# A change to a kernel

A Trainium2 kernel in raw Bass. Each change is traced through the code before it is run; then its result is given, and at the end why.

## The inputs

The reference program's inputs, by name, type and shape:

~~~text
x: float32 [1, 2048, 256]
ctx_768: float32 [1, 1601, 192]
g_xattn: float32 [1]
g_ffn: float32 [1]
L0_xattn_Wq: float32 [256, 256]
L0_xattn_bq: float32 [256]
L0_xattn_Wk: float32 [256, 192]
L0_xattn_bk: float32 [256]
L0_xattn_Wv: float32 [256, 192]
L0_xattn_bv: float32 [256]
L0_xattn_Wo: float32 [256, 256]
L0_xattn_bo: float32 [256]
L0_ffn_clip_x: float32 [1]
L0_ffn_clip_down: float32 [1]
L0_ffn_w_gate: float32 [704, 256]
L0_ffn_w_up: float32 [704, 256]
L0_ffn_w_down: float32 [256, 704]
~~~

## The kernel

This version passes the check below. Parts that the changes do not touch are left out, as marked.

~~~python
from contextlib import ExitStack
import numpy as np
import concourse.bass as bass
from concourse import mybir
F32 = mybir.dt.float32
BF16 = mybir.dt.bfloat16
ALU = mybir.AluOpType
ACT = mybir.ActivationFunctionType
AX = mybir.AxisListType
I32 = mybir.dt.int32
RMAX = bass.bass_isa.ReduceOp.max
P = 128
NQ, D = 2048, 256
NK, DC = 1601, 192
HEADS, HD = 16, 16
SCALE = 1.0 / float(np.sqrt(HD))
FF = 704
EPS = 1e-5
QMAX = 127.0
MAGIC = 1.5 * 2.0 ** 23
TOK = NQ // P
QB = 512
NB = NQ // QB
GH = 4
NG = HEADS // GH
KT = -(-NK // P)
KLAST = NK - (KT - 1) * P
TERMS = 6
SHIFT = TERMS * HD
QROWS = SHIFT + 3
K_PART = [2, 1, 0, 1, 0, 0]
Q_RUNS = [3, 2, 1]
PSLOTS = 4
ROOT_GUESS = 1597463007.0
WARM, WARM_LOAD, WARM_X, WARM_H = 14, 54, 44, 48
LAG = 2
PRING = 4
HALVES = D // P
CC = DC // 2
KCH = [(0, 401), (401, 400), (801, 400), (1201, 400)]
IT = -(-FF // P)
ILAST = FF - (IT - 1) * P
QT = QB // P
TILES = GH * QT
MAIN = NK // 512
TAIL0 = MAIN * 512
CHUNKS = [([i], r) for i in range(TILES) for r in range(MAIN)]
CHUNKS += [(list(range(a, b)), MAIN) for a, b in ((0, 6), (6, 11), (11, TILES))]
NCH = len(CHUNKS)
EARLY = 24
SOON = 7
MXR, SCR = 4, 3
def chunk_plan():
    plan = []
    for s in range(KT):
        who, s, n, total, first = (1, s, SOON, NCH - EARLY, EARLY) if s < SOON else (2, s - SOON, KT - SOON, EARLY, 0)
        plan.append([(who, first + c) for c in range(total * s // n, total * (s + 1) // n)])
    return plan
PLAN = chunk_plan()
def extra_plan():
    plan = {}
    for t in range(12):
        plan.setdefault((2, SOON + t) if t < KT - SOON else (3, t - KT + SOON), []).append(("o", t))
    for k in range(8 + 6):
        plan.setdefault((3, 4 + 8 * k // 14), []).append(("w", k))
    plan[3, 11].append(("d", 0))
    plan[3, KT - 1] = [("p", q) for q in range(4)]
    return plan
EXTRA = extra_plan()
EXTRAS = [e for at in sorted(EXTRA) for e in EXTRA[at]]
LASTP = EXTRAS.index(("p", 0))
def score_bank(g, i):
    return (i + g) % SCR
def score_back(g, i):
    return {0: 1, 1: 4, 2: 4}.get(i, SCR) if g == 0 else SCR
def rows(kt):
    return P if kt < KT - 1 else KLAST
def irows(i):
    return P if i < IT - 1 else ILAST
def build(nc, x, ctxT, WqT, WkT, WvT, WoP, bq, bk, bv, bo, wg, wu, wd, g_x, g_f, clip_x, clip_d, out):
    with ExitStack() as ctx:
        sb = lambda name, shape, dt=F32: ctx.enter_context(nc.sbuf_tensor(name, shape, dt))
        sem = lambda name: ctx.enter_context(nc.semaphore(name))
        x_sb = sb("x_sb", [P, TOK, D])
        KSf = sb("KSf", [P, HEADS * NK // 2])
        KS = KSf[:, :].bitcast(BF16).rearrange("p (h n) -> p h n", h=HEADS)
        QS = sb("QS", [P, NG, GH, QB], BF16)
        V = sb("V", [P, KT, HEADS, 2 * HD])
        probs = sb("probs", [P, PRING, GH, QB])
        big = sb("big", [P, 4 * NQ])
        OT = big[:, 0:2 * NQ].rearrange("p (a n) -> p a n", a=2)
        OdT = big[:, 2 * NQ:2 * NQ + 2 * QB].rearrange("p (a n) -> p a n", a=2)
        xn = sb("xn", [P, TOK, D])
        ident = sb("ident", [P, P])
        identb = sb("identb", [P, P], BF16)
# ... lines 96 to 98 left out
        bk_sb = sb("bk_sb", [P, HALVES])
        mx = sb("mx", [P, 2, TILES, MAIN + 1])
        hmx = sb("hmx", [P, 32])
        nm = sb("nm", [P, 32])
        nmT = sb("nmT", [P, 32])
        nmr = sb("nmr", [P, 32])
        nparts = sb("nparts", [P, 3, 32], BF16)
        U = sb("U", [P, 2, QB])
        UT = sb("UT", [P, QB])
        rs = sb("rs", [P, QB // 32])
        R = sb("R", [P, QB])
        stats = sb("stats", [P, TOK, 6])
        mv = sb("mv", [P, TOK, 2])
        std = sb("std", [P, TOK])
        root = sb("root", [P, 3, TOK])
        far = sb("far", [P, 3, TOK])
        rstd = sb("rstd", [P, TOK])
        eps_sb = sb("eps_sb", [P, 1])
        magic = sb("magic", [P, 1])
        unmagic = sb("unmagic", [P, 1])
        scal = sb("scal", [P, 24])
        w_f = xn[:, 0:IT, :]
        wint = xn[:].rearrange("p t d -> p (t d)")[:, IT * D:IT * D + 3 * IT * D // 2].bitcast(BF16).rearrange(
            "p (w i d) -> p w i d", w=3, i=IT)
        wsc = sb("wsc", [P, 3, IT])
        winv = sb("winv", [P, 3, IT])
        PS = ctx.enter_context(nc.psum_tensor("PS", [P, 8, 512], F32))
        pw = probs[:].rearrange("p a b n -> p (a b n)")
        pf = pw[:, 0:2048].rearrange("p (s n) -> p s n", s=PSLOTS)
        pres = pw[:, 2048:4096].rearrange("p (s n) -> p s n", s=PSLOTS)
        parts = pw[:, 4096:7168].bitcast(BF16).rearrange("p (s k n) -> p s k n", s=PSLOTS, k=3)
        wq_sb = pw[:, 7168:7680].rearrange("p (a m) -> p a m", a=HALVES)
        wka, wkb = pw[0:CC, 7680:7936], pw[0:CC, 7936:8192]
        ctxa, ctxb = big[0:CC, 4096:4096 + NK], big[0:CC + 1, 5700:5700 + NK]
        wva, wvb = big[0:CC, 7302:7558], big[0:CC + 1, 7558:7814]
        ctxx = V[:].rearrange("p a b c -> p (a b c)")
        xn2 = lambda n: (big[:, 4 * NQ - 12 * D + 4 * D * n:4 * NQ - 8 * D + 4 * D * n].rearrange("p (t d) -> p t d", t=4) if n < 3
                         else xn[:, 12:16, :])
        xnT = OT
        hid = KSf[:, 0:IT * NQ].rearrange("p (i n) -> p i n", i=IT)
# ... lines 139 to 142 left out
        wdT = qs[:, 2 * HALVES * FF:2 * HALVES * FF + IT * D].rearrange("p (i d) -> p i d", i=IT)
        qsf = qs[:, 2 * HALVES * FF + IT * D:3 * GH * QB].bitcast(F32)
        hq = big[:, 0:IT * NQ // 2].bitcast(BF16).rearrange("p (i n) -> p i n", i=IT)
        upb = ctxx[:, 4 * QB:8 * QB].rearrange("p (r n) -> p r n", r=4)
        silu = ctxx[:, 0:4 * QB].rearrange("p (r n) -> p r n", r=4)
        diag = qsf[:, 0:D].rearrange("p (a n) -> p a n", a=2)
        ones = qsf[:, D:D + P]
        wrow = qsf[:, D + P:2 * D + P]
        (TGX, TGF, CX, CD, AMAX, AALL, SX, INVX, HMAX, HALL, SH, INVH, SIGX, SIGD, EX, ED, DUMMY) = range(17)
        col = lambda c: scal[:, c:c + 1]
        q_scr = nc.dram_tensor("q_scr", [HEADS, 3, HD, NQ], BF16, kind="Internal").ap()
        k_scr = nc.dram_tensor("k_scr", [3, HEADS, HD, NK], BF16, kind="Internal").ap()
        m_scr = nc.dram_tensor("m_scr", [3, GH * QB], BF16, kind="Internal").ap()
        x_in = [sem(f"x_in{i}") for i in range(4)]
        ctx_in, wk_in, wq_in, bq_in, wv_in = (sem("ctx_in"), sem("wk_in"), sem("wq_in"), sem("bq_in"), sem("wv_in"))
        wo_in, small_in = (sem("wo_in"), sem("small_in"))
        consts = sem("consts")
        stat_ch, st2, far_ch, u_ch, nm_ch = (sem("stat_ch"), sem("st2"), sem("far_ch"), sem("u_ch"), sem("nm_ch"))
        var_ready, std_ready, rstd_ready, xn_ready = (sem("var_ready"), sem("std_ready"), sem("rstd_ready"), sem("xn_ready"))
        mm_done, evac = (sem("mm_done"), sem("evac"))
        parts_out = [sem(f"parts_out{i}") for i in range(PSLOTS)]
        res_done, mid_cast, parts_done = (sem("res_done"), sem("mid_cast"), sem("parts_done"))
        k_in = [sem(f"k_in{i}") for i in range(NG)]
        q_in = [sem(f"q_in{i}") for i in range(NG)]
        ones_in = sem("ones_in")
        mx_scores, mx_reduced, nparts_ready, m_out, shift_in = (sem("mx_scores"), sem("mx_reduced"), sem("nparts_ready"), sem("m_out"), sem("shift_in"))
        scores, exp_done, probs_free = (sem("scores"), sem("exp_done"), sem("probs_free"))
        u_ready, r_ready, u_free, odd_moved, odd_free = (sem("u_ready"), sem("r_ready"), sem("u_free"), sem("odd_moved"), sem("odd_free"))
        tanh_ready, sig_ready, bias_ch, bias_done = (sem("tanh_ready"), sem("sig_ready"), sem("bias_ch"), sem("bias_done"))
        wload, wmax, wq_ch, wint_ready, diag_ready = (sem("wload"), sem("wmax"), sem("wq_ch"), sem("wint_ready"), sem("diag_ready"))
        extra_mm, extra_done = (sem("extra_mm"), sem("extra_done"))
        o_mm, x2_ready, var2, std2, xn2_ready = (sem("o_mm"), sem("x2_ready"), sem("var2"), sem("std2"), sem("xn2_ready"))
        scales_ready = sem("scales_ready")
        amax_ready, amax_all, sc_ready, f_u, f_xq = (sem("amax_ready"), sem("amax_all"), sem("sc_ready"), sem("f_u"), sem("f_xq"))
        tr_mm, turned_act, turned_dve = (sem("tr_mm"), sem("turned_act"), sem("turned_dve"))
        gu_mm, silu_ready, up_ready, h_pool, h_ready = (sem("gu_mm"), sem("silu_ready"), sem("up_ready"), sem("h_pool"), sem("h_ready"))
        table_in = sem("table_in")
        hmax_ready, hmax_all, sch_ready, hu_ready, hp_ready = (sem("hmax_ready"), sem("hmax_all"), sem("sch_ready"), sem("hu_ready"), sem("hp_ready"))
        hl_ready, hq_ready = (sem("hl_ready"), sem("hq_ready"))
        d_mm, y_tmp, y_ready, y_last, stored = (sem("d_mm"), sem("y_tmp"), sem("y_ready"), sem("y_last"), sem("stored"))
        START = [("k", 0, 0), ("t", 0, 0), ("t", 1, 0), ("k", 0, 1), ("q", 0, 0), ("k", 0, 2), ("k", 0, 3)]
        FIRST = len(START)
        LATER = [("q", 1, 0)] + [("k", 1, c) for c in range(4)]
        for n in range(1, NB):
            LATER += [("t", 0, n), ("t", 1, n), ("q", 0, n), ("q", 1, n)]
        VALUES = [("v", kt, 0) for kt in range(KT)]
        START += LATER + VALUES
        SB = 4
        HOST = 5
        at = {e: i for i, e in enumerate(START)}
        PARTED = [e for e in START if e[0] in "kq"]
# ... lines 194 to 196 left out
        LENT, LOWERED = 3, 2
        OWN = 2
        POOLED = [k for k in range(NB * IT - 2) if k % 3 != 2]
        pooled = lambda k: sum(i <= k for i in POOLED)
        direct = lambda k: k + 1 - pooled(k)
        def tile_read(eng, k):
            if k in POOLED:
                eng.wait_ge(up_ready, pooled(k))
            else:
                eng.wait_ge(h_ready, direct(k))
        def tile_formed(eng, k):
            if k in POOLED:
                eng.wait_ge(h_pool, pooled(k))
            else:
                eng.wait_ge(h_ready, direct(k))
# ... lines 212 to 214 left out
        def _(sp):
            for n in range(4):
                if n == 1:
                    sp.dma_start(ctxa[:, :], ctxT[0:CC, :]).then_inc(ctx_in, 16)
                    sp.dma_start(ctxb[0:CC, :], ctxT[CC:DC, :]).then_inc(ctx_in, 16)
                    sp.dma_start(wq_sb[:, :, :], WqT.rearrange("(a p) m -> p a m", p=P)).then_inc(wq_in, 16)
                sp.dma_start(x_sb[:, 4 * n:4 * n + 4, :], x[512 * n:512 * n + 512, :].rearrange("(t p) d -> p t d", p=P)).then_inc(x_in[n], 16)
            sp.dma_start(wva[:, :], WvT[0:CC, :]).then_inc(wv_in, 16)
            sp.dma_start(wvb[0:CC, :], WvT[CC:DC, :]).then_inc(wv_in, 16)
# ... lines 224 to 228 left out
            sp.wait_ge(consts, 5)
            sp.dma_start(KS[SHIFT:QROWS, 1:HEADS, :], KS[SHIFT:QROWS, 0:1, :].to_broadcast([3, HEADS - 1, NK])).then_inc(ones_in, 16)
            def parts_to_dram(i, ps=range(3)):
                kind, m, c = PARTED[i]
                w = width(PARTED[i])
                if kind == "k":
                    if 2 in ps:
                        sp.wait_ge(parts_done, i + 1)
                        dst = k_scr.rearrange("s h d n -> (h d) s n")[P * m:P * m + P, :, KCH[c][0]:KCH[c][0] + w]
                        sp.dma_start(dst, parts[:, i % PSLOTS, :, 0:w]).then_inc(parts_out[i % PSLOTS], 16)
                    return
                for p in ps:
                    sp.wait_ge((evac, mid_cast, parts_done)[p], (at[PARTED[i]] if p == 0 else i) + 1)
                    sp.dma_start(q_scr[8 * m:8 * m + 8, p, :, QB * c:QB * c + w], parts[:, i % PSLOTS, p, 0:w]).then_inc(parts_out[i % PSLOTS], 16)
            def all_in_dram(n, first=0):
                for r in range(PSLOTS):
                    last = max([i for i in range(first, n) if i % PSLOTS == r], default=None)
                    if last is not None:
                        sp.wait_ge(parts_out[r], stored_by(r, last + 1))
            def load_k(g):
                for t in range(TERMS):
                    sp.dma_start(KS[HD * t:HD * t + HD, GH * g:GH * g + GH, :],
                                 k_scr[K_PART[t], GH * g:GH * g + GH].rearrange("h d n -> d h n")).then_inc(k_in[g], 16)
            def load_q(b, g):
                r0 = 0
                for n in Q_RUNS:
                    sp.dma_start(QS[r0:r0 + HD * n, g, :, :],
                                 q_scr[GH * g:GH * g + GH, 0:n, :, bass.ds(b * QB, QB)].rearrange("h s d n -> (s d) h n")).then_inc(q_in[g], 16)
                    r0 += HD * n
            def shift(b, g):
                n = group(b, g)
                sp.wait_ge(nparts_ready, n + 1)
                for a in range(4):
                    sp.dma_start(m_scr.rearrange("s (c a r) -> a c s r", c=16, a=4)[a], nparts[32 * a:32 * a + 16, :, :]).then_inc(m_out, 16)
                sp.wait_ge(m_out, 64 * n + 64)
                sp.dma_start(QS[SHIFT:SHIFT + 3, g, :, :], m_scr.rearrange("s (h n) -> s h n", h=GH)).then_inc(shift_in, 16)
                sp.wait_ge(shift_in, 16 * n + 16)
            q0 = part_at[("q", 0, 0)]
            for i in range(HOST):
                parts_to_dram(i)
            all_in_dram(q0 + 1, q0)
            load_q(0, 0)
            all_in_dram(HOST)
            load_k(0)
            load_q(0, 1)
            load_k(1)
            for i in range(HOST, len(PARTED)):
                parts_to_dram(i)
            shift(0, 0)
            all_in_dram(len(PARTED))
            for g in (2, 3):
                load_q(0, g)
                load_k(g)
            def body(b, last):
                for g in range(NG):
                    if not (last and g == NG - 1):
                        shift(b + (g + 1) // NG, (g + 1) % NG)
                    if not last:
                        sp.wait_ge(scores, 52 * group(b, g) + 52)
                        load_q(b + 1, g)
                    if g % 2 and not (last and g == NG - 1):
                        sp.wait_ge(u_free, group(b, g) + 3)
                        for j in range(GH):
                            sp.dma_start(OT[32 * j + HD:32 * j + 2 * HD, g // 2, bass.ds(b * QB, QB)],
                                         OdT[32 * j:32 * j + HD, g // 2, :]).then_inc(odd_moved, 16)
                        sp.wait_ge(odd_moved, 64 * (2 * b + g // 2) + 64)
                        sp.sem_inc(odd_free, 1)
# ... lines 296 to 298 left out
            for t in range(TOK):
                if t < TOK - 4:
                    sp.wait_ge(y_ready, t + 1)
                else:
                    sp.wait_ge(y_last, t - TOK + 5)
                sp.dma_start(out[P * t:P * t + P, :], xn[:, t, :]).then_inc(stored, 16)
            sp.wait_ge(stored, 16 * TOK)
        @block.gpsimd
        def _(pool):
            def const(n, ins):
                ins.then_inc(consts, 1)
                pool.wait_ge(consts, n)
# ... lines 311 to 321 left out
            def low_part(i):
                w = width(PARTED[i])
                s = i % PSLOTS
                pool.wait_ge(mid_cast, i + 1)
                pool.tensor_tensor(parts[:, s, 2, 0:w], pres[:, s, 0:w], parts[:, s, 1, 0:w], ALU.subtract).then_inc(parts_done, 1)
# ... lines 327 to 334 left out
            def w_views(w):
                if w < 2:
                    return w_f, wint[:, w, :, :], IT
                flat = lambda v: v.rearrange("p a b -> p (a b)")[:, 0:2 * FF].rearrange("p (a b) -> p a b", a=2)
                return flat(w_f), flat(wint[:, w]), 2
            def load_weight(w):
                if w < 2:
                    src = (wg, wu)[w]
                    pool.dma_start(w_f[:, 0:IT - 1, :], src[0:(IT - 1) * P, :].rearrange("(i p) d -> p i d", p=P)).then_inc(wload, 16)
                    pool.dma_start(w_f[0:ILAST, IT - 1, :], src[(IT - 1) * P:FF, :]).then_inc(wload, 16)
                else:
                    pool.dma_start(w_views(w)[0], wd.rearrange("(i p) d -> p i d", p=P)).then_inc(wload, 16)
            def round_weight(w):
                wv, wi, nt = w_views(w)
                done = w * (IT + 1)
                pool.wait_ge(wmax, w + 1)
                for i in range(nt):
                    pool.tensor_scalar(wv[:, i, :], wv[:, i, :], winv[:, w, i:i + 1], MAGIC, ALU.mult, ALU.add).then_inc(wq_ch, 1)
                pool.wait_ge(wq_ch, done + nt)
                pool.tensor_scalar(wv, wv, MAGIC + QMAX, MAGIC - QMAX - 1, ALU.min, ALU.max).then_inc(wq_ch, 1)
                pool.wait_ge(wq_ch, done + nt + 1)
                pool.tensor_scalar(wi, wv, -MAGIC, 1.0, ALU.add, ALU.mult).then_inc(wint_ready, 1)
                pool.wait_ge(wint_ready, w + 1)
            pool.wait_ge(evac, at[("t", 1, NB - 1)] + 1)
            pool.wait_ge(parts_done, len(PARTED))
            const(11, pool.memset(w_f[ILAST:P, IT - 1, :], 1.0))
            load_weight(0)
            pool.wait_ge(tanh_ready, 2)
            pool.wait_ge(xn_ready, TOK)
            pool.tensor_scalar(bo_sb[:, :], bo_sb[:, :], col(TGX), 0.0, ALU.mult, ALU.add).then_inc(bias_ch, 1)
            pool.wait_ge(bias_ch, 1)
            for t in range(TOK):
                pool.tensor_tensor(x_sb[:, t, :], x_sb[:, t, :], bo_sb[:, :], ALU.add).then_inc(bias_done, 1)
            pool.wait_ge(parts_done, len(PARTED))
            round_weight(0)
            load_weight(1)
            def outputs(b, last):
                for g in range(NG):
                    n = group(b, g)
                    if last and g == NG - 1:
                        break
                    pool.wait_ge(r_ready, n + 1)
                    if g % 2:
                        pool.wait_ge(odd_free, 2 * b + g // 2 + 1)
                        dst = OdT[:, g // 2, :]
                    else:
                        dst = OT[:, g // 2, bass.ds(b * QB, QB)]
                    pool.tensor_tensor(dst, U[:, g % 2, :], R[:, :], ALU.mult).then_inc(u_free, 1)
                    if last and g == 1:
                        round_weight(1)
                        load_weight(2)
                    if last and g == 2:
                        round_weight(2)
            with pool.Fori(0, NB - 1) as b:
# ... lines 389 to 392 left out
            for k in POOLED:
                n, i = k // IT, k % IT
                r = irows(i)
                pool.wait_ge(up_ready, pooled(k))
                pool.tensor_tensor(hid[0:r, i, QB * n:QB * n + QB], silu[0:r, k % 4, :], upb[0:r, k % 4, :], ALU.mult).then_inc(h_pool, 1)
                if r < P:
                    pool.wait_ge(h_pool, pooled(k))
# ... lines 400 to 402 left out
            for n in range(1, NB):
                h = hid[:, LENT:IT - 1, QB * n:QB * n + QB]
                pool.tensor_scalar(h, h, col(INVH), MAGIC, ALU.mult, ALU.add).then_inc(hp_ready, 1)
            for t in range(TOK - 4):
                pool.wait_ge(y_tmp, t + 1)
                pool.tensor_tensor(xn[:, t, :], xn[:, t, :], x_sb[:, t, :], ALU.add).then_inc(y_ready, 1)
        @block.scalar
        def _(act):
# ... lines 411 to 414 left out
            def sqrt_var(n):
                act.wait_ge(var_ready, 4 * n + 4)
                act.activation(std[:, 4 * n:4 * n + 4], mv[:, 4 * n:4 * n + 4, 1], ACT.Sqrt, bias=eps_sb[:, 0:1]).then_inc(std_ready, 1)
            def middle(k):
                w = width(PARTED[k])
                s = k % PSLOTS
                act.wait_ge(res_done, k + 1)
                act.activation(parts[:, s, 1, 0:w], pres[:, s, 0:w], ACT.Identity).then_inc(mid_cast, 1)
            act.wait_ge(consts, 3)
            for i, e in enumerate(START):
                kind, m, c = e
                src = PS[:, i % SB, :]
                if i == 0:
                    sqrt_var(0)
                if i == FIRST:
                    for n in range(1, 4):
                        sqrt_var(n)
                    act.wait_ge(small_in, 80)
                    act.activation(col(TGX), col(TGX), ACT.Tanh).then_inc(tanh_ready, 1)
                    act.activation(col(TGF), col(TGF), ACT.Tanh).then_inc(tanh_ready, 1)
                    act.activation(scal[:, EX:EX + 2], scal[:, CX:CX + 2], ACT.Exp, scale=-1.0).then_inc(sig_ready, 1)
                act.wait_ge(mm_done, i + 1)
                if kind == "t":
                    act.activation(xnT[:, m, QB * c:QB * c + QB], src, ACT.Identity).then_inc(evac, 1)
                elif kind == "v":
                    r = rows(m)
                    act.activation(V[0:r, m, :, 0:HD], src[0:r, 0:D].rearrange("p (h d) -> p h d", h=HEADS), ACT.Identity).then_inc(evac, 1)
                else:
                    w = width(e)
                    bias = (bk_sb if kind == "k" else bq_sb)[:, m:m + 1]
                    k = part_at[e]
                    s = k % PSLOTS
                    if i == 0:
                        act.wait_ge(bq_in, 32)
                    if k >= PSLOTS:
                        act.wait_ge(parts_out[s], stored_by(s, k))
                    act.activation(parts[:, s, 0, 0:w], src[:, 0:w], ACT.Identity, bias=bias)
                    act.activation(pf[:, s, 0:w], src[:, 0:w], ACT.Identity, bias=bias).then_inc(evac, 1)
                    if k > HOST:
                        middle(k - 1)
                    if k == len(PARTED) - 1:
                        middle(k)
            def output_out(b, g):
                n = group(b, g)
                act.wait_ge(probs_free, KT * n + KT + PRING)
                act.wait_ge(u_free, n + 1)
                act.activation(U[:, g % 2, :], PS[:, SCR, :], ACT.Identity).then_inc(u_ready, 1)
            def exps(b, g, kt, between=None):
                n = group(b, g)
                r = rows(kt)
                q = KT * n + kt
                act.wait_ge(probs_free, q + 1)
                for j in range(GH):
                    if j == 2 and between:
                        output_out(*between)
                    act.wait_ge(scores, 4 * q + j + 1)
                    act.activation(probs[0:r, (KT * g + kt) % PRING, j, :], PS[0:r, score_bank(g, GH * kt + j), :], ACT.Exp, scale=SCALE).then_inc(exp_done, 1)
            for r in range(PSLOTS):
                act.wait_ge(parts_out[r], stored_by(r, len(PARTED)))
            for kt in range(LAG):
                exps(0, 0, kt)
            def body(b, last):
                for g in range(NG):
                    for kt in range(LAG, KT):
                        exps(b, g, kt)
                    if not (last and g == NG - 1):
                        for kt in range(LAG):
                            exps(b + (g + 1) // NG, (g + 1) % NG, kt, (b, g) if kt == LAG - 1 else None)
                    else:
                        output_out(b, g)
# ... lines 485 to 487 left out
            act.wait_ge(var2, TOK)
            act.activation(std[:, TOK - 4:TOK], mv[:, TOK - 4:TOK, 1], ACT.Sqrt, bias=eps_sb[:, 0:1]).then_inc(std2, 1)
            act.activation(col(DUMMY), eps_sb[:, 0:1], ACT.Silu).then_inc(table_in, 1)
            act.wait_ge(sc_ready, 1)
            act.wait_ge(xn2_ready, 1)
            def turned_x(n):
                act.wait_ge(tr_mm, n + 1)
                act.activation(xqT[:, :, QB * n:QB * n + QB], PS[:, 4 + n, :].bitcast(BF16).rearrange("p (a q) -> p a q", a=HALVES),
                               ACT.Identity).then_inc(turned_act, 1)
            for n in (1, 3):
                if n == 3:
                    act.wait_ge(xn2_ready, 2)
                act.activation(xn2(n), xn2(n), ACT.Identity, scale=col(INVX), bias=magic[:, 0:1]).then_inc(f_u, 1)
            for n in range(2):
                turned_x(n)
            act.wait_ge(scales_ready, 1)
            for k in range(NB * IT):
# ... lines 505 to 507 left out
                if k >= 4:
                    tile_formed(act, k - 4)
                act.activation(silu[0:r, k % 4, :], PS[0:r, 2 * (k % 4), :], ACT.Silu, scale=winv[0:r, 0, i:i + 1]).then_inc(silu_ready, 1)
                if k in POOLED:
                    act.activation(upb[0:r, k % 4, :], PS[0:r, 2 * (k % 4) + 1, :], ACT.Identity, scale=winv[0:r, 1, i:i + 1]).then_inc(up_ready, 1)
            act.wait_ge(sch_ready, 1)
            def round_h(n, r, i0, i1):
                h = hid[0:r, i0:i1, QB * n:QB * n + QB]
                act.activation(h, h, ACT.Identity, scale=scal[0:r, INVH:INVH + 1], bias=magic[0:r, 0:1]).then_inc(hu_ready, 1)
            def lower_clip_h(n, r, i0, i1):
                act.activation(hq[0:r, i0:i1, QB * n:QB * n + QB], hid[0:r, i0:i1, QB * n:QB * n + QB], ACT.Relu,
                               bias=unmagic[0:r, 0:1]).then_inc(hl_ready, 1)
            for n in range(NB):
                i0, i1 = (OWN, IT - 1) if n == 0 else (0, LENT)
# ... lines 522 to 528 left out
        def _(pe):
            def start_tile(i):
                kind, m, c = e = START[i]
                dst = PS[:, i % SB, :]
                if i >= SB:
                    pe.wait_ge(evac, i - SB + 1)
                if kind == "k":
                    if i == 0:
                        pe.wait_ge(ctx_in, 32)
                        pe.wait_ge(wk_in, 32)
                    c0, w = KCH[c]
                    pe.matmul(dst[:, 0:w], wka[:, P * m:P * m + P], ctxa[:, c0:c0 + w], start=True, stop=False)
                    mm = pe.matmul(dst[:, 0:w], wkb[:, P * m:P * m + P], ctxb[0:CC, c0:c0 + w], start=False, stop=True)
                elif kind == "t":
                    if m == 0:
                        pe.wait_ge(xn_ready, 4 * c + 4)
                    if m == 0 and c == 0:
                        pe.wait_ge(consts, 2)
                    for t in range(4):
                        mm = pe.transpose(dst[:, P * t:P * t + P], xn[:, 4 * c + t, P * m:P * m + P], ident[:, :])
                elif kind == "q":
                    if m == 0 and c == 0:
                        pe.wait_ge(wq_in, 16)
                    pe.wait_ge(evac, at[("t", 1, c)] + 1)
                    for a in range(HALVES):
                        mm = pe.matmul(dst[:, :], wq_sb[:, a, P * m:P * m + P], xnT[:, a, QB * c:QB * c + QB], start=(a == 0), stop=(a == 1))
                else:
                    if m == 0:
                        pe.wait_ge(wv_in, 48)
                        pe.wait_ge(consts, 4)
                    r = rows(m)
                    pe.matmul(dst[0:r, 0:D], ctxa[:, P * m:P * m + r], wva[:, :], start=True, stop=False)
                    mm = pe.matmul(dst[0:r, 0:D], ctxb[:, P * m:P * m + r], wvb[:, :], start=False, stop=True)
                mm.then_inc(mm_done, 1)
            def keep_warm(n, bank):
                for _ in range(n):
                    pe.matmul(PS[:, bank, 0:P], ident[:, :], ident[:, :], start=True, stop=True)
            pe.wait_ge(consts, 2)
            keep_warm(WARM, 7)
            for i in range(FIRST):
                start_tile(i)
            keep_warm(WARM_LOAD, 7)
            def max_chunk(b, g, c):
                n = group(b, g)
                tiles, r = CHUNKS[c]
                if c == 0:
                    pe.wait_ge(k_in[g], 96)
                    pe.wait_ge(q_in[g], 48 * b + 48)
                pe.wait_ge(mx_reduced, NCH * n + c + 1)
                bank = 4 + (NCH * g + c) % MXR
                w = 512 if r < MAIN else NK - TAIL0
                for k, i in enumerate(tiles):
                    j, t = i // QT, i % QT
                    mm = pe.matmul(PS[:, bank, k * w:k * w + w], QS[0:SHIFT, g, j, P * t:P * t + P], KS[0:SHIFT, GH * g + j, 512 * r:512 * r + w],
                                   start=True, stop=True)
                mm.then_inc(mx_scores, 1)
            def qk(b, g, kt, j):
                n = group(b, g)
                if kt == 0 and j == 0:
                    pe.wait_ge(shift_in, 16 * n + 16)
                r = rows(kt)
                i = GH * kt + j
                if not (isinstance(n, int) and n == 0 and i < SCR):
                    pe.wait_ge(exp_done, 4 * KT * n + i + 1 - score_back(g, i))
                pe.matmul(PS[0:r, score_bank(g, i), :], KS[0:QROWS, GH * g + j, P * kt:P * kt + r], QS[0:QROWS, g, j, :],
                          start=True, stop=True).then_inc(scores, 1)
            def pv(b, g, kt):
                n = group(b, g)
                r = rows(kt)
                if kt == 0:
                    pe.wait_ge(u_ready, n + 1)
                pe.wait_ge(exp_done, 4 * (KT * n + kt) + 4)
                for j in range(GH):
                    mm = pe.matmul(PS[32 * j:32 * j + 32, SCR, :], V[0:r, kt, GH * g + j, :], probs[0:r, (KT * g + kt) % PRING, j, :],
                                   start=(kt == 0), stop=(kt == KT - 1), skip_group_check=True)
                mm.then_inc(probs_free, 1)
            def step(b, g, kt, pvs, chunks):
                chunks = list(chunks)
                for j in range(GH):
                    if kt is not None:
                        qk(b, g, kt, j)
                    if chunks:
                        max_chunk(*chunks.pop(0))
                    if j == 1 and pvs is not None:
                        pv(*pvs)
                while chunks:
                    max_chunk(*chunks.pop(0))
# ... lines 616 to 621 left out
            pe.wait_ge(evac, len(START))
            pe.wait_ge(ones_in, 16)
            for kt in range(LAG):
                step(0, 0, kt, None, [])
# ... lines 626 to 691 left out
            def turn_x(n):
                pe.wait_ge(f_xq, n + 1)
                dst = PS[:, 4 + n, :].bitcast(BF16)
                for a in range(HALVES):
                    for t in range(4):
                        mm = pe.transpose(dst[:, QB * a + P * t:QB * a + P * t + P], xq[:, 4 * n + t, P * a:P * a + P], identb[:, :])
                mm.then_inc(tr_mm, 1)
# ... lines 699 to 729 left out
        @block.vector
        def _(dve):
            chained = [0]
            def link(ins):
                chained[0] += 1
                ins.then_inc(stat_ch, 1)
                dve.wait_ge(stat_ch, chained[0])
            def stats_of(n):
                dve.wait_ge(x_in[n], 16)
                for t in range(4 * n, 4 * n + 4):
                    chained[0] += 1
                    dve.bn_stats(stats[:, t, :], x_sb[:, t, :]).then_inc(stat_ch, 1)
                dve.wait_ge(stat_ch, chained[0])
                for t in range(4 * n, 4 * n + 4):
                    dve.bn_aggr(mv[:, t, :], stats[:, t, :]).then_inc(var_ready, 1)
            def inverse_root(n):
                dve.wait_ge(std_ready, n + 1)
                dve.reciprocal(rstd[:, 4 * n:4 * n + 4], std[:, 4 * n:4 * n + 4]).then_inc(rstd_ready, 1)
            def normalise(n):
                inverse_root(n)
                dve.wait_ge(rstd_ready, n + 1)
                for t in range(4 * n, 4 * n + 4):
                    dve.tensor_scalar(xn[:, t, :], x_sb[:, t, :], mv[:, t, 0:1], rstd[:, t:t + 1], ALU.subtract, ALU.mult).then_inc(xn_ready, 1)
            def cut(i, step):
                if not 0 <= i < HOST:
                    return
                w = width(PARTED[i])
                s = i % PSLOTS
                if step == 0:
                    dve.wait_ge(evac, at[PARTED[i]] + 1)
                    if i >= PSLOTS:
                        dve.wait_ge(parts_done, i - PSLOTS + 1)
                    dve.tensor_tensor(pres[:, s, 0:w], pf[:, s, 0:w], parts[:, s, 0, 0:w], ALU.subtract).then_inc(res_done, 1)
                elif step == 1:
                    dve.wait_ge(res_done, i + 1)
                    dve.tensor_copy(parts[:, s, 1, 0:w], pres[:, s, 0:w]).then_inc(mid_cast, 1)
                else:
                    dve.wait_ge(mid_cast, i + 1)
                    dve.tensor_tensor(parts[:, s, 2, 0:w], pres[:, s, 0:w], parts[:, s, 1, 0:w], ALU.subtract).then_inc(parts_done, 1)
            stats_of(0)
            normalise(0)
            for i in range(HOST + 1):
                cut(i, 0)
                cut(i - 1, 2)
                cut(i, 1)
            for n in range(1, 4):
                stats_of(n)
            for n in range(1, 4):
                normalise(n)
            dve.sem_inc(probs_free, PRING)
            dve.sem_inc(u_free, 2)
            dve.sem_inc(u_ready, 1)
            dve.sem_inc(odd_free, 2)
            dve.sem_inc(mx_reduced, MXR)
            dve.wait_ge(consts, 7)
            def weight_scales(w):
                nt = IT if w < 2 else 2
                wv = w_f[:, :, :] if w < 2 else w_f.rearrange("p a b -> p (a b)")[:, 0:2 * FF].rearrange("p (a b) -> p a b", a=2)
                dve.wait_ge(wload, (32, 64, 80)[w])
                link(dve.tensor_reduce(wsc[:, w, 0:nt], wv, AX.X, ALU.max, apply_absolute_value=True))
                link(dve.tensor_scalar(wsc[:, w, 0:nt], wsc[:, w, 0:nt], 1.0 / QMAX, None, ALU.mult))
                dve.reciprocal(winv[:, w, 0:nt], wsc[:, w, 0:nt]).then_inc(wmax, 1)
            def reduce_chunk(b, g, c):
                n = group(b, g)
                tiles, r = CHUNKS[c]
                bank = PS[:, 4 + (NCH * g + c) % MXR, :]
                dve.wait_ge(mx_scores, NCH * n + c + 1)
                i, w = tiles[0], NK - TAIL0
                src = bank if r < MAIN else bank[:, 0:len(tiles) * w].rearrange("p (i k) -> p i k", k=w)
                dve.tensor_reduce(mx[:, g % 2, i:i + len(tiles), r], src, AX.X, ALU.max).then_inc(mx_reduced, 1)
                if c == NCH - 1:
                    dve.wait_ge(mx_reduced, NCH * n + NCH + MXR)
                    dve.tensor_reduce(nm[:, 0:TILES], mx[:, g % 2, :, :], AX.X, ALU.max, negate=True).then_inc(nm_ch, 1)
                    dve.wait_ge(nm_ch, 5 * n + 1)
                    dve.transpose(nmT[:, :], nm[:, :]).then_inc(nm_ch, 1)
# ... lines 805 to 819 left out
            def output_scales():
                dve.wait_ge(scores, 4 * KT * (NB * NG - 1))
                link(dve.tensor_scalar(wsc[:, 2, 0:2], wsc[:, 2, 0:2], col(TGF), None, ALU.mult))
                link(dve.memset(ones, 1.0))
                for a in range(2):
                    last = dve.tensor_scalar(diag[:, a, :], ident[:, :], wsc[:, 2, a:a + 1], None, ALU.mult)
                last.then_inc(diag_ready, 1)
            def inverse_roots():
                n = TOK - 4
                y, v, t = (root[:, k, 0:n] for k in range(3))
                link(dve.tensor_scalar(v, mv[:, 0:n, 1], EPS, None, ALU.add))
                link(dve.tensor_scalar(t.bitcast(I32), v.bitcast(I32), 1, None, ALU.logical_shift_right))
                link(dve.tensor_scalar(y.bitcast(I32), t.bitcast(I32), -1.0, ROOT_GUESS, ALU.mult, ALU.add))
                for step in range(3):
                    link(dve.tensor_tensor(t, y, y, ALU.mult))
                    link(dve.scalar_tensor_tensor(t, t, -0.5, v, ALU.mult, ALU.mult))
                    out = rstd[:, 0:n] if step == 2 else y
                    link(dve.scalar_tensor_tensor(out, t, 1.5, y, ALU.add, ALU.mult))
            def second_normalise(n, signal):
                for t in range(4):
                    q = 4 * n + t
                    last = dve.tensor_scalar(xn2(n)[:, t, :], x_sb[:, q, :], mv[:, q, 0:1], rstd[:, q:q + 1], ALU.subtract, ALU.mult)
                if signal:
                    last.then_inc(xn2_ready, 1)
            def x_after(t, src):
                dve.scalar_tensor_tensor(x_sb[:, t, :], src, col(TGX), x_sb[:, t, :], ALU.mult, ALU.add).then_inc(x2_ready, 1)
            def x_stats(t):
                dve.wait_ge(x2_ready, t + 1)
                dve.bn_stats(stats[:, t, :], x_sb[:, t, :]).then_inc(st2, 1)
            def x_ends(t0, t1):
                dve.tensor_reduce(far[:, 0, t0:t1], x_sb[:, t0:t1, :], AX.X, ALU.max).then_inc(far_ch, 1)
                dve.tensor_reduce(far[:, 1, t0:t1], x_sb[:, t0:t1, :], AX.X, ALU.min).then_inc(far_ch, 1)
            def extra(e):
                kind, k = EXTRAS[e]
# ... lines 854 to 859 left out
                if kind == "o":
# ... lines 861 to 864 left out
                    dve.wait_ge(st2, k + 1)
                    dve.bn_aggr(mv[:, k, :], stats[:, k, :]).then_inc(var2, 1)
                    if k == TOK - 5:
                        dve.wait_ge(var2, TOK - 4)
                elif kind == "d":
                    dve.tensor_copy(wrow, bank[:, 0:D]).then_inc(extra_done, 1)
                elif k < 8:
                    w, a, part = k // 4, (k // 2) % 2, k % 2
                    n0, n1 = ((0, 512), (512, FF))[part]
                    if k == 0:
                        dve.wait_ge(scores, 4 * KT * (NB * NG - 1))
                    dve.tensor_copy(wT[:, w, a, n0:n1], src[:, 0:n1 - n0]).then_inc(extra_done, 1)
                else:
                    r = irows(k - 8)
# ... lines 879 to 881 left out
            def body(b, last):
                done = 0
                for g in range(NG):
# ... lines 885 to 906 left out
                    dve.wait_ge(u_ch, 2 * n + 1)
                    dve.reciprocal(rs[:, :], UT[:, HD:QB:32]).then_inc(u_ch, 1)
                    dve.wait_ge(u_ch, 2 * n + 2)
                    dve.wait_ge(u_free, n + 2)
# ... lines 911 to 915 left out
            dve.wait_ge(odd_free, 2 * NB)
            dve.tensor_tensor(OdT[:, 1, :], U[:, 1, :], R[:, :], ALU.mult).then_inc(u_free, 1)
            dve.wait_ge(sig_ready, 1)
            link(dve.tensor_scalar(scal[:, EX:EX + 2], scal[:, EX:EX + 2], 1.0, None, ALU.add))
# ... lines 920 to 926 left out
            for t in range(TOK - 4, TOK):
                dve.wait_ge(st2, t + 1)
                dve.bn_aggr(mv[:, t, :], stats[:, t, :]).then_inc(var2, 1)
            x_ends(TOK - 4, TOK)
            dve.wait_ge(var2, TOK)
# ... lines 932 to 944 left out
            def round_x(n):
                chained[0] += 1
                dve.tensor_scalar(xn2(n), xn2(n), col(INVX), MAGIC, ALU.mult, ALU.add).then_inc(stat_ch, 1)
            def clip_x(n):
                if n % 2:
                    dve.wait_ge(f_u, n // 2 + 1)
                else:
                    dve.wait_ge(stat_ch, chained[0])
                link(dve.tensor_scalar(xq[:, 4 * n:4 * n + 4, :], xn2(n), -MAGIC, QMAX, ALU.add, ALU.min))
                dve.tensor_scalar(xq[:, 4 * n:4 * n + 4, :], xq[:, 4 * n:4 * n + 4, :], -QMAX - 1, None, ALU.max).then_inc(f_xq, 1)
            round_x(0)
            clip_x(0)
            dve.tensor_scalar(winv[:, 0:2, :], wsc[:, 0:2, :], col(SX), None, ALU.mult).then_inc(scales_ready, 1)
            clip_x(1)
            round_x(2)
# ... lines 960 to 967 left out
            BACK = 2
            for k in range(NB * IT + BACK):
                if k < NB * IT and k not in POOLED:
# ... lines 971 to 973 left out
                    dve.scalar_tensor_tensor(hid[0:r, i, QB * n:QB * n + QB], PS[0:r, 2 * (k % 4) + 1, :], winv[0:r, 1, i:i + 1],
                                             silu[0:r, k % 4, :], ALU.mult, ALU.mult).then_inc(h_ready, 1)
                if k >= BACK:
                    q = k - BACK
# ... lines 978 to 987 left out
            def round_h(n, i0, i1):
                chained[0] += 1
                h = hid[:, i0:i1, QB * n:QB * n + QB]
                dve.tensor_scalar(h, h, col(INVH), MAGIC, ALU.mult, ALU.add).then_inc(stat_ch, 1)
                dve.wait_ge(stat_ch, chained[0])
            def clip_h(n):
                q = lambda r, i0, i1: hq[0:r, i0:i1, QB * n:QB * n + QB]
                def both(r, i0, i1):
                    link(dve.tensor_scalar(q(r, i0, i1), hid[0:r, i0:i1, QB * n:QB * n + QB], -MAGIC, QMAX, ALU.add, ALU.min))
                    dve.tensor_scalar(q(r, i0, i1), q(r, i0, i1), -QMAX - 1, None, ALU.max).then_inc(hq_ready, 1)
                if n == 0:
                    dve.wait_ge(hu_ready, 1)
# ... lines 1000 to 1009 left out
            def scaled(n):
                for t in range(4 * n, 4 * n + 4):
                    dve.wait_ge(d_mm, t + 1)
                    dve.tensor_tensor(xn[:, t, :], PS[:, t % 6, 0:D], wrow, ALU.mult).then_inc(y_tmp, 1)
                    if n == NB - 1:
                        dve.wait_ge(y_tmp, t + 1)
                        dve.tensor_tensor(xn[:, t, :], xn[:, t, :], x_sb[:, t, :], ALU.add).then_inc(y_last, 1)
            round_h(0, 0, OWN)
            clip_h(0)
# ... lines 1019 to 1024 left out
def _wo_rows(wo):
    import numpy as _np
    pairs = wo.reshape(2, 2, 4, 16, 256).transpose(2, 1, 3, 0, 4)
    laid = _np.zeros((4, 2, 16, 4, 256), wo.dtype)
    laid[:, :, :, 0:2] = pairs
    laid[:, 0, :, 2] = pairs[:, 0, :, 1]
    laid[:, 0, :, 3] = pairs[:, 1, :, 1]
    return laid.reshape(128, 4, 256)
def kernel(**inputs):
# ... lines 1034 to 1050 left out
    aps = [nc.dram_tensor("in_" + k, v.shape, _mybir.dt.from_np(v.dtype), kind="ExternalInput").ap() for k, v in laid.items()]
    out = nc.dram_tensor("out", (2048, 256), _mybir.dt.float32, kind="ExternalOutput").ap()
# ... lines 1053 to 1056 left out
~~~

## The check

Each version is built for the chip and then run in the instruction-level simulator with its race detector on. The run must end, and the outputs must be finite and agree with the reference within bounds. A version can fail by a data race, a semaphore race, a deadlock, NaN or inf, wrong values, a read of memory that it has not written, or a refusal by the build. The simulator fills memory that was never written with NaN and refuses most reads of bytes that still belong to an earlier tile.

## Change 1, to the kernel above

~~~diff
--- before.py
+++ after.py
@@ -44,9 +44,10 @@
 TILES = GH * QT
 MAIN = NK // 512
 TAIL0 = MAIN * 512
-CHUNKS = [([i], r) for i in range(TILES) for r in range(MAIN)]
+CHUNKS = [([i], r) for r in range(MAIN) for i in range(TILES)]
 CHUNKS += [(list(range(a, b)), MAIN) for a, b in ((0, 6), (6, 11), (11, TILES))]
 NCH = len(CHUNKS)
+KSPLIT = 1024
 EARLY = 24
 SOON = 7
 MXR, SCR = 4, 3
@@ -113,6 +114,7 @@
         root = sb("root", [P, 3, TOK])
         far = sb("far", [P, 3, TOK])
         rstd = sb("rstd", [P, TOK])
+        shift1 = sb("shift1", [P, TOK])
         eps_sb = sb("eps_sb", [P, 1])
         magic = sb("magic", [P, 1])
         unmagic = sb("unmagic", [P, 1])
@@ -158,13 +160,14 @@
         wo_in, small_in = (sem("wo_in"), sem("small_in"))
         consts = sem("consts")
         stat_ch, st2, far_ch, u_ch, nm_ch = (sem("stat_ch"), sem("st2"), sem("far_ch"), sem("u_ch"), sem("nm_ch"))
+        shift_ready, xn_act = (sem("shift_ready"), sem("xn_act"))
         var_ready, std_ready, rstd_ready, xn_ready = (sem("var_ready"), sem("std_ready"), sem("rstd_ready"), sem("xn_ready"))
         mm_done, evac = (sem("mm_done"), sem("evac"))
         parts_out = [sem(f"parts_out{i}") for i in range(PSLOTS)]
         res_done, mid_cast, parts_done = (sem("res_done"), sem("mid_cast"), sem("parts_done"))
         k_in = [sem(f"k_in{i}") for i in range(NG)]
         q_in = [sem(f"q_in{i}") for i in range(NG)]
-        ones_in = sem("ones_in")
+        ones_in, k_rest = sem("ones_in"), sem("k_rest")
         mx_scores, mx_reduced, nparts_ready, m_out, shift_in = (sem("mx_scores"), sem("mx_reduced"), sem("nparts_ready"), sem("m_out"), sem("shift_in"))
         scores, exp_done, probs_free = (sem("scores"), sem("exp_done"), sem("probs_free"))
         u_ready, r_ready, u_free, odd_moved, odd_free = (sem("u_ready"), sem("r_ready"), sem("u_free"), sem("odd_moved"), sem("odd_free"))
@@ -245,10 +248,10 @@
                     last = max([i for i in range(first, n) if i % PSLOTS == r], default=None)
                     if last is not None:
                         sp.wait_ge(parts_out[r], stored_by(r, last + 1))
-            def load_k(g):
+            def load_k(g, n0=0, n1=NK, done=None):
                 for t in range(TERMS):
-                    sp.dma_start(KS[HD * t:HD * t + HD, GH * g:GH * g + GH, :],
-                                 k_scr[K_PART[t], GH * g:GH * g + GH].rearrange("h d n -> d h n")).then_inc(k_in[g], 16)
+                    sp.dma_start(KS[HD * t:HD * t + HD, GH * g:GH * g + GH, n0:n1],
+                                 k_scr[K_PART[t], GH * g:GH * g + GH, :, n0:n1].rearrange("h d n -> d h n")).then_inc(done or k_in[g], 16)
             def load_q(b, g):
                 r0 = 0
                 for n in Q_RUNS:
@@ -268,8 +271,10 @@
                 parts_to_dram(i)
             all_in_dram(q0 + 1, q0)
             load_q(0, 0)
+            all_in_dram(HOST - 1)
+            load_k(0, 0, KSPLIT)
             all_in_dram(HOST)
-            load_k(0)
+            load_k(0, KSPLIT, NK, k_rest)
             load_q(0, 1)
             load_k(1)
             for i in range(HOST, len(PARTED)):
@@ -360,7 +365,8 @@
             const(11, pool.memset(w_f[ILAST:P, IT - 1, :], 1.0))
             load_weight(0)
             pool.wait_ge(tanh_ready, 2)
-            pool.wait_ge(xn_ready, TOK)
+            pool.wait_ge(xn_ready, 8)
+            pool.wait_ge(xn_act, 8)
             pool.tensor_scalar(bo_sb[:, :], bo_sb[:, :], col(TGX), 0.0, ALU.mult, ALU.add).then_inc(bias_ch, 1)
             pool.wait_ge(bias_ch, 1)
             for t in range(TOK):
@@ -429,6 +435,10 @@
                 if i == FIRST:
                     for n in range(1, 4):
                         sqrt_var(n)
+                    for n in (2, 3):
+                        act.wait_ge(shift_ready, n - 1)
+                        for t in range(4 * n, 4 * n + 4):
+                            act.activation(xn[:, t, :], x_sb[:, t, :], ACT.Identity, scale=rstd[:, t:t + 1], bias=shift1[:, t:t + 1]).then_inc(xn_act, 1)
                     act.wait_ge(small_in, 80)
                     act.activation(col(TGX), col(TGX), ACT.Tanh).then_inc(tanh_ready, 1)
                     act.activation(col(TGF), col(TGF), ACT.Tanh).then_inc(tanh_ready, 1)
@@ -541,7 +551,10 @@
                     mm = pe.matmul(dst[:, 0:w], wkb[:, P * m:P * m + P], ctxb[0:CC, c0:c0 + w], start=False, stop=True)
                 elif kind == "t":
                     if m == 0:
-                        pe.wait_ge(xn_ready, 4 * c + 4)
+                        if c < 2:
+                            pe.wait_ge(xn_ready, 4 * c + 4)
+                        else:
+                            pe.wait_ge(xn_act, 4 * c - 4)
                     if m == 0 and c == 0:
                         pe.wait_ge(consts, 2)
                     for t in range(4):
@@ -574,6 +587,8 @@
                 if c == 0:
                     pe.wait_ge(k_in[g], 96)
                     pe.wait_ge(q_in[g], 48 * b + 48)
+                if g == 0 and c == TILES * KSPLIT // 512:
+                    pe.wait_ge(k_rest, 96)
                 pe.wait_ge(mx_reduced, NCH * n + c + 1)
                 bank = 4 + (NCH * g + c) % MXR
                 w = 512 if r < MAIN else NK - TAIL0
@@ -742,12 +757,13 @@
                 dve.wait_ge(stat_ch, chained[0])
                 for t in range(4 * n, 4 * n + 4):
                     dve.bn_aggr(mv[:, t, :], stats[:, t, :]).then_inc(var_ready, 1)
+            RORD = {0: 1, 2: 2, 3: 3, 1: 4}
             def inverse_root(n):
                 dve.wait_ge(std_ready, n + 1)
                 dve.reciprocal(rstd[:, 4 * n:4 * n + 4], std[:, 4 * n:4 * n + 4]).then_inc(rstd_ready, 1)
             def normalise(n):
                 inverse_root(n)
-                dve.wait_ge(rstd_ready, n + 1)
+                dve.wait_ge(rstd_ready, RORD[n])
                 for t in range(4 * n, 4 * n + 4):
                     dve.tensor_scalar(xn[:, t, :], x_sb[:, t, :], mv[:, t, 0:1], rstd[:, t:t + 1], ALU.subtract, ALU.mult).then_inc(xn_ready, 1)
             def cut(i, step):
@@ -772,10 +788,16 @@
                 cut(i, 0)
                 cut(i - 1, 2)
                 cut(i, 1)
-            for n in range(1, 4):
-                stats_of(n)
-            for n in range(1, 4):
-                normalise(n)
+                if i == 0:
+                    stats_of(1)
+            stats_of(2)
+            stats_of(3)
+            for n in (2, 3):
+                inverse_root(n)
+                dve.wait_ge(rstd_ready, RORD[n])
+                dve.scalar_tensor_tensor(shift1[:, 4 * n:4 * n + 4], mv[:, 4 * n:4 * n + 4, 0], -1.0, rstd[:, 4 * n:4 * n + 4],
+                                         ALU.mult, ALU.mult).then_inc(shift_ready, 1)
+            normalise(1)
             dve.sem_inc(probs_free, PRING)
             dve.sem_inc(u_free, 2)
             dve.sem_inc(u_ready, 1)
~~~

### Trace

1. The hunks, in order.
   - `CHUNKS` becomes r-major, and `KSPLIT = 1024` is new.
   - `shift1` is a new SBUF tensor [P, 16], 64 bytes per partition.
   - Semaphores `shift_ready`, `xn_act` and `k_rest` are new.
   - `load_k` takes a column range and a semaphore. Group 0's keys load in two pieces, the first after `all_in_dram(HOST - 1)`.
   - Pool's wait `xn_ready, TOK` becomes `xn_ready, 8` plus `xn_act, 8`.
   - ACT writes xn tiles 8 to 15.
   - PE "t" tiles with c = 2, 3 wait on `xn_act`.
   - `max_chunk` waits on `k_rest` at g == 0, c == 32.
   - `RORD` renumbers the `rstd_ready` waits.
   - DVE moves `stats_of(1)` inside the cut loop, forms `shift1` for n = 2, 3, and normalises block 1 last.

2. Chunk order. TILES = 4*4 = 16, MAIN = 1601//512 = 3, so NCH = 48 + 3 = 51 as before. Chunks 0-15 have r = 0, 16-31 have r = 1, 32-47 have r = 2, and 48-50 are the tails. Does the reduction depend on the order? `reduce_chunk` writes `mx[:, g % 2, i:i + len(tiles), r]` from the same `CHUNKS[c]` that PE used, into distinct elements. The final reduction waits `mx_reduced, NCH * n + NCH + MXR`, which covers all 51 plus the initial 4. The bank, `4 + (NCH * g + c) % MXR`, and the wait `NCH * n + c + 1` go by c alone. With 4 initial counts, chunk c waits until chunk c-4 was reduced, and that is the previous user of its bank within the group. At a group boundary 51 advances both the count and the bank. `PLAN` uses only indices. Part of `reduce_chunk` is left out; the printed writes do not depend on order.

3. Split boundary. Columns read by r = 0 and 1 are 0:1024; r = 2 reads 1024:1536; the tail reads 1536:1601. The new wait sits at c == 16*1024//512 = 32, the first r = 2 chunk. The first piece increments `k_in[0]` six times by 16, which is 96, the value of `pe.wait_ge(k_in[g], 96)`. The second gives `k_rest` 96. Each wait therefore needs every DMA of its semaphore, and no early partial completion can meet it. For g = 1 to 3 the defaults 0, NK and None keep the old behaviour.

4. Can `qk(0, 0, ...)` read columns beyond 1024 before they land? It waits `shift_in` 16, which follows `nparts_ready`, which follows the reduction of chunk 50. That chunk was issued by PE after its own `k_rest` wait. The SP, DVE and PE chain orders every later `qk` behind the second piece. Later batches meet `k_rest` already at 96.

5. Is the DRAM data ready for the first piece? Chunks k00, k01, k02 cover columns 0:1201. The order of `START` makes PARTED k00, k01, q00, k02, k03, so `all_in_dram(4)` covers parts 0 to 3, one per slot, including k02 in slot 3. Columns 801:1024 come from k02. Part 4 (k03) may still be writing columns 1201:1601; these are disjoint bytes from 0:1024 in every row. The second piece, 1024:1601, needs k02 and k03 and comes after `all_in_dram(HOST)`.

6. Shared semaphore suspicion: part 4's DMA also increments `parts_out[0]`, and SP has issued it before the new wait on slot 0. Could its partial increments satisfy the wait for part 0? The Trainium skill's DMA page warns of exactly that when two DMAs in flight share a semaphore. ACT, before writing slot 0 for k = 4, does `act.wait_ge(parts_out[s], stored_by(s, k))`; only then come evac, the cuts, `parts_done` 5 and SP's store of part 4. Part 0 has thus landed in full before part 4 is issued. The helper `stored_by` is among the lines left out; its uses are the same kind as those printed. No race.

7. Destination side: `KS[HD*t:HD*t+HD, 0:4, n0:n1]` covers rows 0 to 95. The ones broadcast writes rows 96 to 98. The pieces share no column. The patterns are [16, 4, 1024] and [16, 4, 577], contiguous in the last dimension, with dim 0 as partitions on the SBUF side.

8. DVE order and deadlock. Pass 0 of the loop runs cut(0,0), cut(0,1), then `stats_of(1)`, which waits `x_in[1]`; SP issues that load without depending on DVE. The counter `chained` goes 4, 8, 12, 16 in issue order. Cuts up to i = 4 need evac at most at["k03"] + 1 = 7, and FIRST = 7, so ACT supplies them before its new block. ACT's wait on slot 0 for k = 4 needs `parts_done` 1, given by cut(0,2) in pass 1, which needs only evac 4. No cycle.

9. At i == FIRST ACT runs `sqrt_var(1..3)`, needing `var_ready` 8, 12, 16. DVE issues `stats_of(2)` and `stats_of(3)` before waiting for `std_ready`. Then `inverse_root(2)` waits 3, `inverse_root(3)` waits 4, and `normalise(1)` waits 2. DVE never waits on `xn_act`, so ACT's wait on `shift_ready` is always met.

10. `rstd_ready` numbering: reciprocals run 0, 2, 3, 1, giving counts 1, 2, 3, 4; `RORD` says the same. The new `scalar_tensor_tensor` reads rstd after wait 2 (n = 2) or 3 (n = 3), and mv after `std_ready`, behind ACT's `var_ready` 12 or 16. It forms (mean * -1) * rstd, hence -mean*rstd, from SBUF fp32 operands of [P, 4] at the same start partition.

11. ACT for n = 2 waits `shift_ready` 1, for n = 3 waits 2; increments come in that order from one engine. Each activation computes x*rstd + shift1, the normalised value, with [P, 1] scale and bias operands. The `x_sb` load is covered through DVE's `x_in` wait. The skill's ScalarE page defines exactly `func(scale * in + bias)` with per-partition pointers, so the result matches `subtract`, `mult` up to fp32 rounding.

12. Readers of xn: block 0 waits `xn_ready` 4; block 1 waits 8 (normalise 0, then 1); block 2 waits `xn_act` 4; block 3 waits 8. The m = 1 tiles follow m = 0 on PE's ordered queue. PE reaching t(0,1) waits for DVE, which is free by then.

13. Does Pool's in-place bias add on `x_sb` overtake a reader? `xn_ready` 8 covers DVE's reads for blocks 0 and 1, and `xn_act` 8 covers ACT's. The `bn_stats` reads finished before `stat_ch` allowed `bn_aggr`. Overwriting xn by `w_f` waits evac of t(1, 3), so all transposes are done. A leftover `wait_ge(xn_ready, TOK)` would hang; none is printed, and the left-out lines cannot be judged.

14. Later, `inverse_roots` rewrites rstd on DVE; by then DVE has waited for `mx_scores`, behind PE's `pe.wait_ge(evac, len(START))`, behind ACT's reads. `shift1` is written once. The growth is 64 bytes, and the total cannot be formed because lines 96 to 98 are left out.

15. Weighing up: no fault was met. The riskiest new access is the early load of columns 0:1024, closed by `all_in_dram(HOST - 1)` for its data and by `pe.wait_ge(k_rest, 96)` for the rest. The forecast is that the version will pass; the remaining risk lies in unseen waits on the renumbered semaphores.

Verdict before the run: it passes the check (chance of passing: 88 in 100).

### Result

The version passed the check.

## Why change 1 passed

A near version failed with a semaphore race:

~~~text
SemaphoreRace: PE (I-2702) waits for semaphore $132 k_in0 >= 96, which can be met by SP (I-92) (incremented it to 16), SP (I-93) (incremented it to 32), SP (I-94) (incremented it to 48), SP (I-95) (incremented it to 64), SP (I-96) (incremented it to 80), SP (I-97) (incremented it to 96) and also by SP (I-97) (incremented it to 96), SP (I-102) (incremented it to 112), SP (I-103) (incremented it to 128), SP (I-104) (incremented it to 144), SP (I-105) (incremented it to 160), SP (I-106) (incremented it to 176): on hardware the wait may pass after either.
~~~

From that version to this one:

~~~diff
--- before.py
+++ after.py
@@ -33,5 +33,5 @@
 PSLOTS = 4
 ROOT_GUESS = 1597463007.0
-WARM, WARM_LOAD, WARM_X, WARM_H = 14, 40, 44, 48
+WARM, WARM_LOAD, WARM_X, WARM_H = 14, 54, 44, 48
 LAG = 2
 PRING = 4
@@ -168,5 +168,5 @@
         k_in = [sem(f"k_in{i}") for i in range(NG)]
         q_in = [sem(f"q_in{i}") for i in range(NG)]
-        ones_in = sem("ones_in")
+        ones_in, k_rest = sem("ones_in"), sem("k_rest")
         mx_scores, mx_reduced, nparts_ready, m_out, shift_in = (sem("mx_scores"), sem("mx_reduced"), sem("nparts_ready"), sem("m_out"), sem("shift_in"))
         scores, exp_done, probs_free = (sem("scores"), sem("exp_done"), sem("probs_free"))
@@ -249,8 +249,8 @@
                     if last is not None:
                         sp.wait_ge(parts_out[r], stored_by(r, last + 1))
-            def load_k(g, n0=0, n1=NK):
+            def load_k(g, n0=0, n1=NK, done=None):
                 for t in range(TERMS):
                     sp.dma_start(KS[HD * t:HD * t + HD, GH * g:GH * g + GH, n0:n1],
-                                 k_scr[K_PART[t], GH * g:GH * g + GH, :, n0:n1].rearrange("h d n -> d h n")).then_inc(k_in[g], 16)
+                                 k_scr[K_PART[t], GH * g:GH * g + GH, :, n0:n1].rearrange("h d n -> d h n")).then_inc(done or k_in[g], 16)
             def load_q(b, g):
                 r0 = 0
@@ -275,5 +275,5 @@
             load_k(0, 0, KSPLIT)
             all_in_dram(HOST)
-            load_k(0, KSPLIT, NK)
+            load_k(0, KSPLIT, NK, k_rest)
             load_q(0, 1)
             load_k(1)
@@ -589,5 +589,5 @@
                     pe.wait_ge(q_in[g], 48 * b + 48)
                 if g == 0 and c == TILES * KSPLIT // 512:
-                    pe.wait_ge(k_in[0], 192)
+                    pe.wait_ge(k_rest, 96)
                 pe.wait_ge(mx_reduced, NCH * n + c + 1)
                 bank = 4 + (NCH * g + c) % MXR
~~~

The place most likely to break was the split of group 0's key load, since both pieces are issued with no wait for the first to land. Here `load_k(0, 0, KSPLIT)` puts six increments of 16 on `k_in[0]`, exactly the 96 of `pe.wait_ge(k_in[g], 96)`. `load_k(0, KSPLIT, NK, k_rest)` puts its own six on `k_rest`, met at c = 32 by `pe.wait_ge(k_rest, 96)`. Each wait needs every DMA of its piece.

In the near version the second piece also used `k_in[g]`, with a later wait for 192. Its run reported `k_in0 >= 96` reachable by I-92 to I-97, or by I-97 with I-102 to I-106: six increments either way. The second set is likely one DMA of the first piece and five of the second, so PE could read keys in columns 0:1024 not yet loaded. The wait for 192 needed all twelve and is not blamed.

The rule comes from the message, and the Trainium skill's page on DMA bandwidth and descriptors agrees: two DMAs in flight at once must not share a semaphore when a wait that counts only one of them can be met by the other's increments. The original kernel had only six DMAs on `k_in[0]`. The `WARM_LOAD` edit has no bearing on this. The reported bad order on a chip is not run.

The trace in hindsight. The forecast was right. Step 3 decided it: it counted 96 for each piece and said "no early partial completion can meet it", which rules out the exact fault of the near version. Step 6 tested the same hazard on `parts_out[0]`, but leans on `stored_by`, which is left out; step 4's link from the reduction to `nparts_ready` and step 14's place of the `inverse_roots` call also rest on left-out lines. The pass settles step 14's unformed space total and, for the simulator, step 13's doubt about a leftover wait on `xn_ready`.

To carry over. When a DMA load is split so that a reader may start on the first piece, check that the early wait's semaphore gets increments from that piece alone, or that the later piece's increments are ordered after that wait or after the first piece's increments.
